# A change to a kernel

A Trainium2 kernel in Tile. Each change is traced through the code before it is run; then its result is given, and at the end why.

## The inputs

The reference program's inputs, by name, type and shape:

~~~text
L0_attn_x: float32 [2, 1024, 512]
L0_attn_Wqkv: float32 [512, 384]
L0_attn_bqkv: float32 [384]
L0_attn_Wo: float32 [128, 512]
L0_attn_bo: float32 [512]
L0_ffn_gate_qweight: int32 [64, 1376]
L0_ffn_gate_scales: float32 [4, 1376]
L0_ffn_gate_qzeros: int32 [4, 172]
L0_ffn_gate_g_idx: int32 [512]
L0_ffn_up_qweight: int32 [64, 1376]
L0_ffn_up_scales: float32 [4, 1376]
L0_ffn_up_qzeros: int32 [4, 172]
L0_ffn_up_g_idx: int32 [512]
L0_ffn_down_qweight: int32 [172, 512]
L0_ffn_down_scales: float32 [10, 512]
L0_ffn_down_qzeros: int32 [10, 64]
L0_ffn_down_g_idx: int32 [1376]
~~~

## The kernel

This version passes the check below. Parts that the changes do not touch are left out, as marked.

~~~python
import math
from contextlib import ExitStack
import concourse.bass as bass
import concourse.tile as tile
from concourse import mybir
from concourse.masks import make_identity
from concourse._compat import with_exitstack
F32 = mybir.dt.float32
F16 = mybir.dt.float16
BF16 = mybir.dt.bfloat16
I32 = mybir.dt.int32
AF = mybir.ActivationFunctionType
ALU = mybir.AluOpType
AX = mybir.AxisListType
PSUM = bass.MemoryType.PSUM
P = 128
PACK = 8
BITS = 4
MAXQ = 15
EPS = 1e-5
CB = 512
@with_exitstack
# ... lines 23 to 25 left out
):
    nc = tc.nc
    B, S, H = x.shape
    D = wo.shape[0]
    INTER = g_qw.shape[1]
    NTOK = B * S
    TB = 512
    NB = NTOK // TB
    TPB = TB // P
    KC = H // P
    FC = (INTER + P - 1) // P
    NCB = (INTER + CB - 1) // CB
    FPB = CB // P
    QT = S // P
    BPS = S // TB
    ISD = 1.0 / math.sqrt(D)
    def fw(fc):
        return min(P, INTER - fc * P)
    of = out.flatten_outer_dims()
    const = ctx.enter_context(tc.tile_pool(name="g_const", bufs=1))
    xnp = ctx.enter_context(tc.tile_pool(name="g_xnp", bufs=2))
    small = ctx.enter_context(tc.tile_pool(name="g_small", bufs=4))
    ps_mm = ctx.enter_context(tc.tile_pool(name="g_ps_mm", bufs=2, space=PSUM))
    ps_acc = ctx.enter_context(tc.tile_pool(name="g_ps_acc", bufs=2, space=PSUM))
    ps_tr = ctx.enter_context(tc.tile_pool(name="g_ps_tr", bufs=2, space=PSUM))
    wg = {}
    wu = {}
    for n in range(NCB):
        w = min(CB, INTER - n * CB)
        for kc in range(KC):
            wg[kc, n] = const.tile([P, w], F32, tag=f"wg{kc}_{n}", name=f"wg{kc}_{n}")
            wu[kc, n] = const.tile([P, w], F32, tag=f"wu{kc}_{n}", name=f"wu{kc}_{n}")
    wd = [const.tile([P, H], F32, tag=f"wd{fc}", name=f"wd{fc}") for fc in range(FC)]
    hG = [
        const.tile([P, min(4, FC - 4 * g), TB], F32, tag=f"hG{g}", name=f"hG{g}") for g in range((FC + 3) // 4)
    ]
    hT = [hG[fc // 4][:, fc % 4, :] for fc in range(FC)]
    wqkv_sb = const.tile([P, KC, 3 * D], F32, tag="wqkv", name="wqkv_sb")
    wo_sb = const.tile([P, H], F32, tag="wo", name="wo_sb")
    bo_sb = const.tile([P, H], F32, tag="bo", name="bo_sb")
    bqk_sb = const.tile([P, 2], F32, tag="bqk", name="bqk_sb")
    bv_sb = const.tile([P, D], F32, tag="bv", name="bv_sb")
    def norm_t(blk):
        mv = small.tile([P, TPB, 2], F32, tag="mv", name=f"mv_{blk}")
        for i in range(TPB):
            st = small.tile([P, 6], F32, tag="st", name=f"st_{blk}_{i}")
            nc.vector.bn_stats(st, xt[blk * TPB + i])
            nc.vector.bn_aggr(mv[:, i, :], st)
        ve = small.tile([P, TPB], F32, tag="ve", name=f"ve_{blk}")
        nc.vector.tensor_scalar(ve, mv[:, :, 1], EPS, None, ALU.add)
        sd = small.tile([P, TPB], F32, tag="sd", name=f"sd_{blk}")
        nc.scalar.activation(sd, ve, AF.Sqrt)
        r0 = small.tile([P, TPB], F32, tag="r0", name=f"r0_{blk}")
        nc.vector.reciprocal(r0, sd)
        t = small.tile([P, TPB], F32, tag="t", name=f"t_{blk}")
        nc.vector.tensor_mul(t, r0, r0)
        nc.vector.tensor_mul(t, t, ve)
        nc.vector.tensor_scalar(t, t, -0.5, 1.5, ALU.mult, ALU.add)
        r = small.tile([P, TPB], F32, tag="r", name=f"r_{blk}")
        nc.vector.tensor_mul(r, r0, t)
        xnT = xnp.tile([P, KC, TB], F32, tag="xnT", name=f"xnT_{blk}")
        for i in range(TPB):
            xn = xnp.tile([P, H], F32, tag="xn", name=f"xn_{blk}_{i}")
            nc.vector.tensor_scalar(
                xn, xt[blk * TPB + i], mv[:, i, 0:1], r[:, i : i + 1], ALU.subtract, ALU.mult
            )
            pt = ps_tr.tile([P, KC, P], F32, tag="tr", name=f"pt_{blk}_{i}")
            for kc in range(KC):
                nc.tensor.transpose(pt[:, kc, :], xn[:, kc * P : (kc + 1) * P], ident)
            nc.vector.tensor_copy(xnT[:, :, i * P : (i + 1) * P], pt)
        return xnT
    def gate_up(blk, xnT, dq=None):
        for fc in range(FC):
            w = fw(fc)
            n, c = fc // FPB, (fc % FPB) * P
            gu = ps_mm.tile([P, 2 * TB], F32, tag="mm", name=f"gu_{blk}_{fc}")
            for half, wt in ((0, wg), (1, wu)):
                for kc in range(KC):
# ... lines 104 to 109 left out
                    )
                if dq is not None:
                    dq(fc, half)
            sg = xnp.tile([P, TB], F32, tag="sg", name=f"sg_{blk}_{fc}")
            nc.scalar.activation(sg[:w], gu[:w, 0:TB], AF.Silu)
            nc.vector.tensor_mul(hT[fc][:w], sg[:w], gu[:w, TB : 2 * TB])
    def down(blk, store):
        for i in range(TPB):
            t = blk * TPB + i
            po = ps_acc.tile([P, H], F32, tag="acc", name=f"po_{blk}_{i}")
            for fc in range(FC):
# ... lines 121 to 127 left out
                )
            nc.vector.scalar_tensor_tensor(xt[t], po, 0.5, xt[t], ALU.mult, ALU.add)
            if store:
                nc.sync.dma_start(of[t * P : (t + 1) * P, :], xt[t])
    GW = {"g": (0, g_sc, g_qz, g_idx), "u": (32, u_sc, u_qz, u_idx), "d": (64, d_sc, d_qz, d_idx)}
    NG = {k: v[1].shape[0] for k, v in GW.items()}
    NP = 64 + NG["d"]
    with tc.tile_pool(name="g_dqc", bufs=1) as dqc, tc.tile_pool(name="g_dqp", bufs=2) as dqp:
        s_all = dqc.tile([NP, INTER], F32, tag="s_all", name="s_all")
        z_all = dqc.tile([NP, INTER], BF16, tag="z_all", name="z_all")
        oh = dqc.tile([NP, INTER], F32, tag="oh", name="oh")
        ohb = dqc.tile([NP, INTER], BF16, tag="ohb", name="ohb")
        sh = dqc.tile([P, 1], I32, tag="sh", name="sh")
        with tc.tile_pool(name="g_prep", bufs=1) as prep:
            qz = prep.tile([NP, INTER // PACK], I32, tag="qz", name="qz")
            idx = prep.tile([NP, INTER], I32, tag="idx", name="idx")
            neg = prep.tile([NP, INTER], F32, tag="neg", name="neg")
            gno = prep.tile([NP, 1], I32, tag="gno", name="gno")
            gnf = prep.tile([NP, 1], F32, tag="gnf", name="gnf")
            ng = prep.tile([NP, 1], F32, tag="ng", name="ng")
            ng1 = prep.tile([NP, 1], F32, tag="ng1", name="ng1")
            nc.vector.memset(idx, 0)
            nc.vector.memset(qz, 0)
            nc.gpsimd.memset(s_all, 0.0)
            nc.gpsimd.memset(gno, -1)
            nc.gpsimd.memset(ng, float(NG["g"]))
            nc.gpsimd.memset(ng[64:NP], float(NG["d"]))
            for p0, sc, zz, ix in GW.values():
                G, K = sc.shape[0], ix.shape[0]
                nc.sync.dma_start(idx[p0 : p0 + G, :K], ix.partition_broadcast(G))
                nc.sync.dma_start(qz[p0 : p0 + G, : zz.shape[1]], zz)
                nc.sync.dma_start(s_all[p0 : p0 + G, : sc.shape[1]], sc)
                nc.gpsimd.iota(gno[p0 : p0 + G], pattern=[[0, 1]], base=0, channel_multiplier=1)
            nc.vector.tensor_copy(gnf, gno)
            nc.vector.tensor_scalar(ng1, ng, -1.0, None, ALU.add)
            nc.gpsimd.iota(sh, pattern=[[0, 1]], base=0, channel_multiplier=1)
            nc.vector.tensor_scalar(sh, sh, PACK - 1, 2, ALU.bitwise_and, ALU.logical_shift_left)
            nc.vector.tensor_scalar(neg, idx, 0.0, ng, ALU.is_lt, ALU.mult)
            nc.vector.tensor_tensor(oh, idx, neg, ALU.add)
            nc.vector.tensor_scalar(oh, oh, 0.0, ng1, ALU.max, ALU.min)
            nc.vector.tensor_scalar(oh, oh, gnf, None, ALU.is_equal)
            nc.vector.tensor_copy(ohb, oh)
            zi = idx.rearrange("g (c j) -> g c j", j=PACK)
            for j in range(PACK):
                nc.vector.tensor_scalar(
                    zi[:, :, j], qz, BITS * j, MAXQ, ALU.logical_shift_right, ALU.bitwise_and
                )
            nc.vector.tensor_scalar(z_all, idx, 1.0, None, ALU.add)
        qws = {"g": g_qw, "u": u_qw, "d": d_qw}
        def dequant(which, kc, c0, dest):
# ... lines 178 to 183 left out
            raw = dqp.tile([P, CB], I32, tag="raw", name=f"raw_{nm}", bufs=2)
# ... lines 185 to 190 left out
            q = dqp.tile([P, CB], I32, tag="q", name=f"q_{nm}", bufs=1)
# ... lines 192 to 194 left out
            ps = ps_tr.tile([P, CB], F32, tag="tr", name=f"ps_{nm}")
            pz = ps_acc.tile([P, CB], F32, tag="acc", name=f"pz_{nm}")
# ... lines 197 to 203 left out
            qd = dqp.tile([P, CB], F32, tag="qd", name=f"qd_{nm}", bufs=1)
            nc.vector.tensor_tensor(qd[:rows, :w], q[:rows, :w], pz[:rows, :w], ALU.subtract)
            nc.vector.tensor_tensor(dest[:rows], qd[:rows, :w], ps[:rows, :w], ALU.mult)
        def col_block(n):
            return [
                lambda which=which, kc=kc, wt=wt: dequant(which, kc, n * CB, wt[kc, n])
                for which, wt in (("g", wg), ("u", wu))
                for kc in range(KC)
            ]
# ... lines 213 to 221 left out
        for fc in range(FC):
            slots.setdefault(2 * fc + 1, []).append(lambda fc=fc: dequant("d", fc, 0, wd[fc]))
        def dq_slot(fc, half):
            for work in slots.get(2 * fc + half, []):
                work()
        gate_up(0, xnT, dq_slot)
        nc.sync.dma_start(wqkv_sb, wqkv.rearrange("(kc p) f -> p kc f", p=P))
        nc.sync.dma_start(wo_sb, wo)
        nc.sync.dma_start(bo_sb, bo.partition_broadcast(P))
        nc.sync.dma_start(bv_sb, bqkv[2 * D : 3 * D].partition_broadcast(P))
        nc.sync.dma_start(bqk_sb, bqkv[0 : 2 * D].rearrange("(t p) -> p t", p=P))
    att_x = {}
    for blk in range(NB):
        if blk:
            gate_up(blk, xnT)
        if blk + 1 < NB:
            xnT = norm_t(blk + 1)
        else:
            for j in range(BPS):
                att_x[j] = norm_t(j)
        down(blk, False)
    with tc.tile_pool(name="g_att", bufs=1) as att, tc.tile_pool(name="g_attp", bufs=2) as attp:
        for b in range(B):
            b0 = b * BPS
            qT, kT, v = [], [], []
            for j in range(BPS):
                xa = att_x[b0 + j]
                for nm, col, dst in (("q", 0, qT), ("k", 1, kT)):
                    pq = ps_acc.tile([P, TB], F32, tag="acc", name=f"p{nm}_{b}_{j}")
# ... lines 251 to 258 left out
                    tt = att.tile([P, TB], F32, tag=f"{nm}{j}", name=f"{nm}T_{b}_{j}")
                    nc.vector.tensor_scalar(tt, pq, bqk_sb[:, col : col + 1], None, ALU.add)
                    dst.append(tt)
                pv = ps_acc.tile([P, TPB, D], F32, tag="acc", name=f"pv_{b}_{j}")
# ... lines 263 to 271 left out
                vt = att.tile([P, TPB, D], F32, tag=f"v{j}", name=f"v_{b}_{j}")
                for i in range(TPB):
                    nc.vector.tensor_tensor(vt[:, i, :], pv[:, i, :], bv_sb, ALU.add)
                v.append(vt)
            def scores(i):
                sc = ps_mm.tile([P, S], F32, tag="mm", name=f"sc_{b}_{i}")
                j, c = i // TPB, (i % TPB) * P
                for h in range(BPS):
                    nc.tensor.matmul(
                        sc[:, h * TB : (h + 1) * TB], qT[j][:, c : c + P], kT[h], start=True, stop=True
                    )
                mx = small.tile([P, 1], F32, tag="mx", name=f"mx_{b}_{i}")
                nc.vector.tensor_reduce(mx, sc, AX.X, ALU.max)
                nmx = small.tile([P, 1], F32, tag="nmx", name=f"nmx_{b}_{i}")
                nc.vector.tensor_scalar(nmx, mx, -ISD, None, ALU.mult)
                pr = attp.tile([P, S], F32, tag="pr", name=f"pr_{b}_{i}")
                sm = small.tile([P, 1], F32, tag="sm", name=f"sm_{b}_{i}")
                nc.scalar.activation(pr, sc, AF.Exp, bias=nmx, scale=ISD, accum_out=sm)
                rs = small.tile([P, 1], F32, tag="rs", name=f"rs_{b}_{i}", bufs=QT)
                nc.vector.reciprocal(rs, sm)
                xi = xt[b * QT + i]
                nc.gpsimd.tensor_tensor(xi, xi, bo_sb, ALU.add)
                return pr, rs
            def probs_t(i, pr):
                c = (i % TPB) * P
                for g in range(QT // 4):
                    pt = ps_tr.tile([P, 4, P], F32, tag="tr", name=f"ppt_{b}_{i}_{g}")
                    for kk in range(4):
                        kt = 4 * g + kk
                        nc.tensor.transpose(pt[:, kk, :], pr[:, kt * P : (kt + 1) * P], ident)
                    if g % 2:
                        nc.scalar.copy(hG[g][:, :, c : c + P], pt)
                    else:
                        nc.vector.tensor_copy(hG[g][:, :, c : c + P], pt)
            def attend(j, rss):
                po = ps_acc.tile([P, TB], F32, tag="acc", name=f"pav_{b}_{j}")
# ... lines 308 to 315 left out
                oT = attp.tile([P, TB], F32, tag="oT", name=f"oT_{b}_{j}")
                nc.vector.tensor_copy(oT, po)
                for i in range(TPB):
                    t = b * QT + j * TPB + i
                    pw = ps_acc.tile([P, H], F32, tag="acc", name=f"pw_{b}_{j}_{i}")
                    nc.tensor.matmul(pw, oT[:, i * P : (i + 1) * P], wo_sb, start=True, stop=True)
                    nc.vector.scalar_tensor_tensor(xt[t], pw, rss[i], xt[t], ALU.mult, ALU.add)
            state = {}
            for i in range(QT + 1):
                if i < QT:
                    state[i] = scores(i)
                if i == 2:
                    if b + 1 < B:
                        for j in range(BPS):
                            att_x[b0 + BPS + j] = norm_t(b0 + BPS + j)
                    else:
                        xnT = norm_t(0)
                if i > 0:
# ... lines 334 to 341 left out
SMIN, SMAX = 2.0**-14, 2.0**-6
XS = 2.0**10
HS = 2.0
QS = 2.0**4
WS = 2.0**10
OS = 2.0**-24
LNP = 14 * math.log(2.0)
class Fast:
    def __init__(self, tc, ins, out):
# ... lines 351 to 354 left out
        self.B, self.S, self.H = self.x.shape
# ... lines 356 to 358 left out
        self.KC = self.H // P
        self.FC = (self.INTER + P - 1) // P
        self.GD = self.d_sc.shape[0]
        self.NU = self.NTOK // 512
        self.blocks = [(0, 128), (128, 128), (256, 256), (512, 512), (1024, self.INTER - 1024)]
    def fw(self, fc):
        return min(P, self.INTER - fc * P)
    def load_x(self, p):
        xf = self.x.flatten_outer_dims()
        self.nc.sync.dma_start(
            self.xp[p], xf[2 * p * P : 2 * (p + 1) * P, :].rearrange("(t p) c -> p t c", p=P)
        )
    def before(self, const, ctx, dram):
        nc, tc = self.nc, self.tc
        KC, FC, H, INTER, GD = self.KC, self.FC, self.H, self.INTER, self.GD
        FCP = FC * P
        xf = self.x.flatten_outer_dims()
        pre = ctx.enter_context(tc.tile_pool(name="pre", bufs=1, side="right"))
        pps = ctx.enter_context(tc.tile_pool(name="pre_ps", bufs=1, space=PSUM))
        self.xp = [const.tile([P, 2, H], F32, tag=f"x{i}", name=f"x{i}") for i in range(self.NTOK // P // 2)]
        self.xt = [self.xp[i // 2][:, i % 2, :] for i in range(self.NTOK // P)]
        for i in range(4):
            eng = nc.sync if i % 2 == 0 else nc.scalar
            eng.dma_start(self.xt[i], xf[i * P : (i + 1) * P, :])
        NP = 64 + GD
        self.gw = {"g": (0, KC), "u": (32, KC), "d": (64, GD)}
        s_all = pre.tile([64, FCP], F32, name="s_all")
        qz = pre.tile([NP, INTER // PACK], I32, name="qz")
        nc.gpsimd.memset(qz, 0)
        nc.gpsimd.memset(s_all[:, INTER:FCP], 1.0)
        for k, z in (("g", self.g_qz), ("u", self.u_qz), ("d", self.d_qz)):
            p0, G = self.gw[k]
            nc.gpsimd.dma_start(qz[p0 : p0 + G, : z.shape[1]], z)
        raw0 = self.load_raw([("g", 0, 0), ("u", 0, 0)], self.blocks[0][1], pre, all_kc=True)
        for k, s in (("g", self.g_sc), ("u", self.u_sc)):
            p0, G = self.gw[k]
            nc.scalar.dma_start(s_all[p0 : p0 + G, :INTER], s)
        ga = pre.tile([P, 2, KC], I32, name="ga")
        gd = pre.tile([32, INTER // 32], I32, name="gd")
        nsc = INTER * KC // P
        nsd = GD * H // P
        sc = pre.tile([P, 3, nsc], F32, name="sc")
        nc.vector.memset(sc[:, 2, :], SMAX)
        flat = lambda s, p: s.rearrange("g c -> (g c)").rearrange("(p j) -> p j", p=p)
        nc.gpsimd.dma_start(ga[:, 0, :], self.g_idx.rearrange("(p j) -> p j", p=P))
        nc.gpsimd.dma_start(ga[:, 1, :], self.u_idx.rearrange("(p j) -> p j", p=P))
        nc.gpsimd.dma_start(gd, self.d_idx.rearrange("(p j) -> p j", p=32))
        nc.scalar.dma_start(sc[:, 0, :], flat(self.g_sc, P))
        nc.scalar.dma_start(sc[:, 1, :], flat(self.u_sc, P))
        nc.scalar.dma_start(sc[:, 2, 0:nsd], flat(self.d_sc, P))
        nr = (GD - 1) * H // P
        sa = pre.tile([P, nr], F32, name="sa")
        sb = pre.tile([P, nr], F32, name="sb")
        nc.scalar.dma_start(sa, flat(self.d_sc[0 : GD - 1, :], P))
        nc.scalar.dma_start(sb, flat(self.d_sc[1:GD, :], P))
        self.ident = const.tile([P, P], F32, tag="ident", name="ident")
        make_identity(nc, self.ident)
        self.sh = const.tile([P, 1], I32, tag="sh", name="sh")
        nc.gpsimd.iota(self.sh, pattern=[[0, 1]], base=0, channel_multiplier=1)
        nc.vector.tensor_scalar(self.sh, self.sh, PACK - 1, 2, ALU.bitwise_and, ALU.logical_shift_left)
        self.sel = const.tile([NP, GD, P], BF16, tag="sel", name="sel")
        for p0, G in self.gw.values():
            nc.scalar.copy(
                self.sel[p0 : p0 + G, 0:G, :],
                self.ident[p0 : p0 + G, p0 : p0 + G].unsqueeze(2).to_broadcast([G, G, P]),
            )
        self.z_all = const.tile([NP, INTER], BF16, tag="z_all", name="z_all")
        zi = pre.tile([NP, INTER // PACK, PACK], I32, name="zi")
        for j in range(PACK):
            nc.vector.tensor_scalar(zi[:, :, j], qz, BITS * j, MAXQ, ALU.logical_shift_right, ALU.bitwise_and)
        nc.vector.tensor_scalar(self.z_all, zi.rearrange("g c j -> g (c j)"), 1.0, None, ALU.add)
        self.small, self.f2, self.h2 = pre, pre, pre
        self.xT0 = const.tile([P, 2 * KC, 512], F16, tag="xT0", name="xT0")
        self.norm_t(0, "f0", self.xT0, first=True)
        ea = pre.tile([P, 2, KC], I32, name="ea")
        ed = pre.tile([32, INTER // 32], I32, name="ed")
        nc.gpsimd.iota(ea, pattern=[[0, 2], [1, KC]], base=0, channel_multiplier=KC)
        nc.gpsimd.iota(ed, pattern=[[1, INTER // 32]], base=0, channel_multiplier=INTER // 32)
        nc.vector.tensor_scalar(ea, ea, 7, None, ALU.logical_shift_right)
        nc.vector.tensor_scalar(ed, ed, 7, None, ALU.logical_shift_right)
        bad = pre.tile([P, 4], F32, name="bad")
        nea = pre.tile([P, 2, KC], F32, name="nea")
        ned = pre.tile([32, INTER // 32], F32, name="ned")
# ... lines 442 to 446 left out
        sq = pre.tile([P, 3 * nsc], F32, name="sq")
        scf = sc.rearrange("p a j -> p (a j)")
        nc.vector.tensor_tensor(sq, scf, scf, ALU.mult)
        lim = pre.tile([P, 2], F32, name="lim")
        nc.vector.tensor_reduce(lim[:, 0:1], sq, AX.X, ALU.min)
        nc.vector.tensor_reduce(lim[:, 1:2], sq, AX.X, ALU.max)
        nc.vector.tensor_scalar(bad[:, 2:3], lim[:, 0:1], SMIN * SMIN, None, ALU.is_lt)
        nc.vector.tensor_scalar(bad[:, 3:4], lim[:, 1:2], SMAX * SMAX, None, ALU.is_gt)
        b1 = pre.tile([P, 1], F32, name="b1")
        nc.vector.tensor_reduce(b1, bad, AX.X, ALU.max)
        ones = pre.tile([P, 1], F32, name="ones")
        nc.gpsimd.memset(ones, 1.0)
        pf = pps.tile([1, 1], F32, name="pf")
        nc.tensor.matmul(pf, b1, ones, start=True, stop=True)
        self.flag = const.tile([1, 1], I32, tag="flag", name="flag")
        nc.vector.tensor_copy(self.flag, pf)
        pst = [pps.tile([P, FC, KC], F32, name=f"pst{h}") for h in range(2)]
# ... lines 464 to 470 left out
        sT = pre.tile([P, 2, FC, KC], F32, name="sT")
        for h in range(2):
            nc.vector.tensor_copy(sT[:, h], pst[h])
        self.rho = const.tile([P, 2, FC, KC - 1], F32, tag="rho", name="rho")
        nc.vector.reciprocal(self.rho, sT[:, :, :, 1:KC])
        nc.vector.tensor_tensor(self.rho, self.rho, sT[:, :, :, 0 : KC - 1], ALU.mult)
        self.sF = const.tile([P, 2, FC], F32, tag="sF", name="sF")
        nc.vector.tensor_scalar(self.sF[:, 0, :], sT[:, 0, :, KC - 1], 1.0 / XS, None, ALU.mult)
        nc.vector.tensor_scalar(self.sF[:, 1, :], sT[:, 1, :, KC - 1], HS / XS, None, ALU.mult)
        w = self.blocks[0][1]
        self.iw = {}
        for kc in range(KC):
            self.iw[kc, 0] = const.tile([P, 2, w], F16, tag=f"iw{kc}_0", name=f"iw{kc}_0")
# ... lines 484 to 486 left out
        self.rd_d = dram.tile([P, nr], F32, name="rd_d")
        nc.scalar.dma_start(self.rd_d, sa)
    def norm_t(self, u, tag, xT, first=False):
        nc = self.nc
        mv = self.small.tile([P, 4, 2], F32, tag="mv", name=f"mv_{tag}")
        for i in range(4):
            st = self.small.tile([P, 6], F32, tag="st", name=f"st_{tag}_{i}", bufs=2)
            nc.vector.bn_stats(st, self.xt[4 * u + i])
            nc.vector.bn_aggr(mv[:, i, :], st)
        ve = self.small.tile([P, 4], F32, tag="ve", name=f"ve_{tag}")
        nc.vector.tensor_scalar(ve, mv[:, :, 1], EPS, None, ALU.add)
        y = self.small.tile([P, 4], F32, tag="y", name=f"y_{tag}")
        yi = self.small.tile([P, 4], I32, tag="yi", name=f"yi_{tag}")
        t = self.small.tile([P, 4], F32, tag="t", name=f"t_{tag}")
        nc.vector.tensor_scalar(yi, ve.bitcast(I32), 1, None, ALU.logical_shift_right)
        nc.vector.tensor_scalar(y.bitcast(I32), yi, -1.0, float(0x5F3759DF), ALU.mult, ALU.add)
        for n in range(3):
            nc.vector.tensor_tensor(t, y, y, ALU.mult)
            nc.vector.tensor_tensor(t, t, ve, ALU.mult)
            nc.vector.tensor_scalar(t, t, -0.5, 1.5, ALU.mult, ALU.add)
            nc.vector.scalar_tensor_tensor(y, y, XS if n == 2 else 1.0, t, ALU.mult, ALU.mult)
        for i in range(4):
            kw = dict(bufs=4) if first else {}
            xn = self.f2.tile([P, self.H], F32, tag="f2", name=f"xn_{tag}_{i}", **kw)
            nc.vector.tensor_scalar(
                xn, self.xt[4 * u + i], mv[:, i, 0:1], y[:, i : i + 1], ALU.subtract, ALU.mult
            )
            hl = self.h2.tile([P, 2, self.H], F16, tag="h2", name=f"hl_{tag}_{i}", **kw)
            nc.scalar.copy(hl[:, 0, :], xn)
            lo = nc.vector if first and i % 2 else nc.gpsimd
            lo.tensor_tensor(hl[:, 1, :], xn, hl[:, 0, :], ALU.subtract)
            nc.sync.dma_start(
                xT[:, :, i * P : (i + 1) * P], hl.rearrange("p a c -> p (a c)"), transpose=True
            )
    def load_raw(self, parts, w, pool, all_kc=False):
        nc = self.nc
        nm = "_".join(f"{k}{kc}_{c0}" for k, kc, c0 in parts)
        nk = self.KC if all_kc else 1
        if all_kc:
            raw = pool.tile([P, nk, 2, w], I32, tag="raw0", name=f"raw_{nm}")
        else:
            raw = pool.tile([P, 2, CB], I32, tag="raw", name=f"raw_{nm}", bufs=3)
        for j, (k, kc, c0) in enumerate(parts):
# ... lines 530 to 532 left out
            for n in range(nk):
# ... lines 534 to 537 left out
                )
                nc.sync.dma_start(raw[:, n, j] if all_kc else raw[:rows, j, :w], src)
        return raw
    def unpack(self, parts, w, raw, dest, pool, ps, **kw):
# ... lines 542 to 546 left out
        q = pool.tile([P, 2, CB if kw else w], I32, tag="q", name=f"q_{nm}", bufs=2)
        pz = [
            ps.tile([P, CB], F32, tag="gu", name=f"pz{j}_{nm}", bufs=4) for j in range(n)
# ... lines 550 to 565 left out
    def after(self, ctx):
        nc, tc = self.nc, self.tc
        KC, FC, H, INTER, GD, D = self.KC, self.FC, self.H, self.INTER, self.GD, self.D
        base = ctx.enter_context(tc.tile_pool(name="base", bufs=1))
        self.small = ctx.enter_context(tc.tile_pool(name="small", bufs=2))
        self.f2 = ctx.enter_context(tc.tile_pool(name="f2", bufs=5))
        self.h2 = ctx.enter_context(tc.tile_pool(name="h2", bufs=5))
        self.f4 = ctx.enter_context(tc.tile_pool(name="f4", bufs=2))
        self.xTp = ctx.enter_context(tc.tile_pool(name="xTp", bufs=2))
        self.qkp = ctx.enter_context(tc.tile_pool(name="qkp", bufs=3))
        self.ps = ctx.enter_context(tc.tile_pool(name="ps", bufs=2, space=PSUM))
        NU = self.NU
        self.rd = base.tile([P, GD - 1, H], F32, tag="rd", name="rd")
        self.sd9 = base.tile([P, H], F32, tag="sd9", name="sd9")
        for n, (c0, w) in enumerate(self.blocks):
            for kc in range(KC):
                if n:
                    self.iw[kc, n] = base.tile([P, 2, w], F16, tag=f"iw{kc}_{n}", name=f"iw{kc}_{n}")
        self.iwd2 = [
            base.tile([P, min(2, FC - f), H], F16, tag=f"iwd{f}", name=f"iwd{f}") for f in range(0, FC, 2)
        ]
        self.iwd = [self.iwd2[fc // 2][:, fc % 2, :] for fc in range(FC)]
        self.wq = base.tile([P, 2, KC, 3 * D], F16, tag="wq", name="wq")
        self.woh = base.tile([P, 2, H], F16, tag="woh", name="woh")
        self.bo_sb = base.tile([P, H], F32, tag="bo", name="bo_sb")
        self.bqk = base.tile([P, 2], F32, tag="bqk", name="bqk")
        self.bv = base.tile([P, D], F32, tag="bv", name="bv")
        self.scl = base.tile([P, 1], F32, tag="scl", name="scl")
        self.gam = base.tile([P, 1], F32, tag="gam", name="gam")
        xT = {("f", 0): self.xT0}
        def norm(k, u):
            t = self.xTp.tile([P, 2 * KC, 512], F16, tag="xT", name=f"xT_{k}{u}")
            self.norm_t(u, f"{k}{u}", t)
            xT[k, u] = t
        rd_row = self.rd_d.rearrange("p j -> (p j)")
        def load_rd(g):
            nc.sync.dma_start(self.rd[:, g, :], rd_row[g * H : (g + 1) * H].partition_broadcast(P))
        with tc.tile_pool(name="dq", bufs=1, side="right") as dq:
            def dq_parts(parts, w, dest):
                self.unpack(parts, w, self.load_raw(parts, w, dq), dest, dq, self.ps, cb=1)
            def dq_block(n):
                c0, w = self.blocks[n]
                for kc in range(KC):
                    dq_parts([("g", kc, c0), ("u", kc, c0)], w, self.iw[kc, n])
            def dq_down(f):
                dq_parts([("d", fc, 0) for fc in range(f, min(f + 2, FC))], H, self.iwd2[f // 2])
# ... lines 612 to 614 left out
            def hook0(fc):
                if fc % 2 == 0 and fc + 2 < FC:
                    dq_down(fc + 2)
                if fc < GD - 2:
                    load_rd(fc + 1)
                if fc in (0, 1, 4):
                    dq_block({0: 2, 1: 3, 4: 4}[fc])
                if fc == 2:
                    self.load_x(2)
                    self.load_x(3)
                    nc.sync.dma_start(self.sd9, self.d_sc[GD - 1, :].partition_broadcast(P))
                    nc.vector.tensor_scalar(self.sd9, self.sd9, 0.5 / HS, None, ALU.mult)
                if fc == 5:
                    norm("f", 1)
            self.ffn(0, xT["f", 0], "a", hook0)
        with tc.tile_pool(name="wp", bufs=1, side="right") as wp:
            def hook1(fc):
                if fc == 0:
                    self.load_x(4)
                    self.load_x(5)
                if fc == 2:
                    self.weights(wp)
                if fc == 5:
                    norm("f", 2)
            self.ffn(1, xT["f", 1], "a", hook1)
        with tc.tile_pool(name="att", bufs=2, side="right") as self.att:
            def hook2(fc):
                if fc == 0:
                    self.load_x(6)
                    self.load_x(7)
                if fc == 1:
                    norm("a", 0)
                if fc == 4:
                    self.qkv(0, xT["a", 0])
                    norm("f", 3)
            self.ffn(2, xT["f", 2], "a", hook2)
            def hook3(fc):
                if fc == 1:
                    norm("a", 1)
                if fc == 5:
                    self.qkv(1, xT["a", 1])
                if fc == 6:
                    norm("a", 2)
            self.ffn(3, xT["f", 3], "a", hook3)
            S, A = self.scores, self.attend
            S(0, 0)
            norm("a", 3)
            S(0, 1)
            self.qkv(2, xT["a", 2])
            A(0, 0)
            S(0, 2)
            A(0, 1)
            S(0, 3)
            self.qkv(3, xT["a", 3])
            norm("s", 0)
            A(0, 2)
            S(1, 0)
            A(0, 3)
            S(1, 1)
            norm("s", 1)
            A(1, 0)
            S(1, 2)
            A(1, 1)
            S(1, 3)
            A(1, 2)
            def hook4(fc):
                if fc == 0:
                    A(1, 3)
                if fc == 5:
                    norm("s", 2)
            self.ffn(0, xT["s", 0], "b", hook4)
        for u in range(1, NU):
            self.ffn(u, xT["s", u], "b", lambda fc: norm("s", u + 1) if fc == 5 and 2 <= u + 1 < NU and ("s", u + 1) not in xT else None)
    def ffn(self, u, xT, ph, hook):
        nc = self.nc
        KC, FC, H, GD = self.KC, self.FC, self.H, self.GD
        pd = []
        for p in range(2):
            pd.append(self.ps.tile([P, 2, H], F32, tag="d", name=f"pd_{ph}{u}_{p}"))
        for fc in range(FC):
            w = self.fw(fc)
            n = next(i for i, (c0, cw) in enumerate(self.blocks) if c0 <= fc * P < c0 + cw)
            c = fc * P - self.blocks[n][0]
            nm = f"{ph}{u}_{fc}"
            gu = [self.ps.tile([P, 512], F32, tag="gu", name=f"gu{h}_{nm}", bufs=4) for h in range(2)]
            for kc in range(KC):
                for h in range(2):
                    for part in range(2):
                        nc.tensor.matmul(
                            gu[h][:w],
                            self.iw[kc, n][:, h, c : c + w],
                            xT[:, part * KC + kc, :],
                            start=(kc == 0 and part == 0),
                            stop=(part == 1),
                            skip_group_check=True,
                        )
                    if kc < KC - 1:
                        r = self.rho[:w, h, fc, kc : kc + 1]
                        if h == 0 or kc == 0:
                            nc.scalar.mul(gu[h][:w], gu[h][:w], r)
                        else:
                            nc.vector.tensor_scalar(gu[h][:w], gu[h][:w], r, None, ALU.mult)
            sg = self.f2.tile([P, 512], F32, tag="f2", name=f"sg_{nm}")
            nc.scalar.activation(sg[:w], gu[0][:w], AF.Silu, scale=self.sF[:w, 0, fc : fc + 1])
# ... lines 719 to 721 left out
            hh = self.h2.tile([P, 2, 512], F16, tag="h2", name=f"hh_{nm}")
            nc.scalar.copy(hh[:w, 0, :], sg[:w])
            nc.gpsimd.tensor_tensor(hh[:w, 1, :], sg[:w], hh[:w, 0, :], ALU.subtract)
            for p in range(2):
                for t in range(2):
                    for part in range(2):
                        nc.tensor.matmul(
                            pd[p][:, t, :],
                            hh[:w, part, (2 * p + t) * P : (2 * p + t + 1) * P],
                            self.iwd[fc][:w],
                            start=(fc == 0 and part == 0),
                            stop=(part == 1),
                            skip_group_check=True,
                        )
                if fc < GD - 1:
                    nc.vector.tensor_tensor(
                        pd[p], pd[p], self.rd[:, fc, :].unsqueeze(1).to_broadcast([P, 2, H]), ALU.mult
                    )
            if hook is not None:
                hook(fc)
        of = self.out.flatten_outer_dims()
        for p in range(2):
            y = self.f4.tile([P, 2, H], F32, tag="f4", name=f"y_{ph}{u}_{p}")
            nc.vector.tensor_tensor(y, pd[p], self.sd9.unsqueeze(1).to_broadcast([P, 2, H]), ALU.mult)
            xp = self.xp[2 * u + p]
            nc.gpsimd.tensor_tensor(xp, xp, y, ALU.add)
            if ph == "b":
                r0 = (4 * u + 2 * p) * P
                nc.sync.dma_start(of[r0 : r0 + 2 * P, :].rearrange("(t p) c -> p t c", p=P), xp)
    def weights(self, wp):
        nc, tc = self.nc, self.tc
        KC, H, D = self.KC, self.H, self.D
        nc.sync.dma_start(self.bo_sb, self.bo.partition_broadcast(P))
        nc.sync.dma_start(self.bv, self.bqkv[2 * D : 3 * D].partition_broadcast(P))
        nc.sync.dma_start(self.bqk, self.bqkv[0 : 2 * D].rearrange("(t p) -> p t", p=P))
        w32 = wp.tile([P, KC, 3 * D], F32, name="w32")
        wo32 = wp.tile([P, H], F32, name="wo32")
        nc.sync.dma_start(w32, self.wqkv.rearrange("(kc p) f -> p kc f", p=P))
        nc.sync.dma_start(wo32, self.wo)
        b3 = wp.tile([P, 3], F32, name="b3")
        nc.sync.dma_start(b3, self.bqkv.rearrange("(t p) -> p t", p=P))
        wf = w32.rearrange("p k f -> p (k f)")
        mm = wp.tile([P, 6], F32, name="mm")
# ... lines 765 to 767 left out
        nc.vector.tensor_reduce(mm[:, 3:4], b3, AX.X, ALU.min)
        nc.vector.tensor_scalar(mm[:, 2:4], mm[:, 2:4], 1.0 / 512, None, ALU.mult)
        nc.vector.tensor_reduce(mm[:, 4:5], wo32, AX.X, ALU.max)
        nc.vector.tensor_reduce(mm[:, 5:6], wo32, AX.X, ALU.min)
        mn = wp.tile([P, 6], F32, name="mn")
        nc.vector.tensor_scalar(mn, mm, -1.0, None, ALU.mult)
        nc.vector.tensor_tensor(mm, mm, mn, ALU.max)
        m2 = wp.tile([P, 2], F32, name="m2")
        nc.vector.tensor_reduce(m2[:, 0:1], mm[:, 0:4], AX.X, ALU.max)
        nc.vector.tensor_reduce(m2[:, 1:2], mm[:, 4:6], AX.X, ALU.max)
        pm = self.ps.tile([P, 512], F32, tag="gu", name="pm", bufs=4)
        nc.tensor.transpose(pm[:2, 0:P], m2, self.ident)
        m1 = wp.tile([2, 1], F32, name="m1")
        nc.vector.tensor_reduce(m1, pm[:2, 0:P], AX.X, ALU.max)
        nc.vector.tensor_scalar(m1, m1, 2.0**-40, 2.0**40, ALU.max, ALU.min)
        pw = wp.tile([2, 2], F32, name="pw")
        nc.vector.tensor_scalar(
            pw[:, 0:1].bitcast(I32), m1.bitcast(I32), 0x7F800000, None, ALU.bitwise_and
        )
        nc.vector.tensor_scalar(
            pw[:, 1:2].bitcast(I32), pw[:, 0:1].bitcast(I32), -1.0, float(0x7F000000), ALU.mult, ALU.add
        )
        dg = wp.tile([2, 2, 2], F32, name="dg")
        for j in range(2):
            nc.vector.tensor_scalar(dg[:, j, :], self.ident[:2, :2], pw[:, j : j + 1], None, ALU.mult)
        on2 = wp.tile([2, P], F32, name="on2")
        nc.vector.memset(on2, 1.0)
        pn = self.ps.tile([P, 512], F32, tag="gu", name="pn", bufs=4)
        nc.tensor.matmul(pn[:, 0:4], on2, dg.rearrange("p a b -> p (a b)"), start=True, stop=True)
        ms = wp.tile([P, 4], F32, name="ms")
        nc.vector.tensor_copy(ms, pn[:, 0:4])
        inv = wp.tile([P, 2], F32, name="inv")
        nc.vector.tensor_scalar(inv, ms[:, 2:4], WS, None, ALU.mult)
        wqf = self.wq.rearrange("p a k f -> p a (k f)")
        nc.scalar.mul(wqf[:, 0, :], wf, inv[:, 0:1])
# ... lines 803 to 811 left out
        nc.vector.tensor_tensor(self.scl, ms[:, 0:1], ms[:, 0:1], ALU.mult)
        nc.vector.tensor_scalar(self.scl, self.scl, 1.0 / math.sqrt(D) / QS / QS, None, ALU.mult)
        nc.vector.tensor_tensor(self.gam, ms[:, 0:1], ms[:, 1:2], ALU.mult)
        nc.vector.tensor_scalar(self.gam, self.gam, 1.0 / (QS * OS * WS), None, ALU.mult)
    PARTS = ((0, 0), (0, 1), (1, 0))
    def qkv(self, u, xa):
        nc = self.nc
        KC, D = self.KC, self.D
        sq = QS / (XS * WS)
        qk = self.qkp.tile([P, 2, 2, 512], F16, tag="qk", name=f"qk_{u}")
        vv = self.qkp.tile([P, 2, 4, D], F16, tag="vv", name=f"vv_{u}", bufs=4)
        if u == 0:
            self.qk, self.vv = {}, {}
        self.qk[u], self.vv[u] = qk, vv
        for c in range(2):
            pq = self.ps.tile([P, 512], F32, tag="gu", name=f"pq_{u}_{c}", bufs=4)
            for kc in range(KC):
                for a, m in self.PARTS:
                    nc.tensor.matmul(
                        pq,
                        self.wq[:, a, kc, c * D : (c + 1) * D],
                        xa[:, m * KC + kc, :],
                        start=(kc == 0 and a == 0 and m == 0),
                        stop=(kc == KC - 1 and a == 1),
                    )
            t = self.f2.tile([P, 512], F32, tag="f2", name=f"tq_{u}_{c}")
            nc.vector.tensor_scalar(t, pq, sq, self.bqk[:, c : c + 1], ALU.mult, ALU.add)
            nc.scalar.copy(qk[:, c, 0, :], t)
            nc.gpsimd.tensor_tensor(qk[:, c, 1, :], t, qk[:, c, 0, :], ALU.subtract)
        pv = self.ps.tile([P, 4, D], F32, tag="gu", name=f"pv_{u}", bufs=4)
        for i in range(4):
            for kc in range(KC):
                for a, m in self.PARTS:
                    nc.tensor.matmul(
                        pv[:, i, :],
                        xa[:, a * KC + kc, i * P : (i + 1) * P],
                        self.wq[:, m, kc, 2 * D : 3 * D],
                        start=(kc == 0 and a == 0 and m == 0),
                        stop=(kc == KC - 1 and a == 1),
                    )
        t = self.f2.tile([P, 4, D], F32, tag="f2", name=f"tv_{u}")
        nc.vector.scalar_tensor_tensor(
            t, pv, sq, self.bv.unsqueeze(1).to_broadcast([P, 4, D]), ALU.mult, ALU.add
        )
        nc.scalar.copy(vv[:, 0], t)
        nc.gpsimd.tensor_tensor(vv[:, 1], t, vv[:, 0], ALU.subtract)
        for p in range(2):
            xp = self.xp[2 * u + p]
            nc.gpsimd.tensor_tensor(xp, xp, self.bo_sb.unsqueeze(1).to_broadcast([P, 2, self.H]), ALU.add)
    def scores(self, b, p):
        nc = self.nc
        S, QT = self.S, self.S // P
        pT = self.att.tile([P, 2 * QT, 2 * P], F16, tag="pT", name=f"pT_{b}_{p}", bufs=3)
        if b == 0 and p == 0:
            self.pT, self.rs = {}, {}
        self.pT[b, p] = pT
        for t in range(2):
            i = 2 * p + t
            qu = self.qk[2 * b + i // 4]
            sc = self.ps.tile([P, 2, 512], F32, tag="d", name=f"sc_{b}_{i}")
            for a, m in self.PARTS:
                for h in range(2):
                    nc.tensor.matmul(
                        sc[:, h, :],
                        qu[:, 0, a, (i % 4) * P : (i % 4 + 1) * P],
                        self.qk[2 * b + h][:, 1, m, :],
                        start=(a == 0 and m == 0),
                        stop=(a == 1),
                        skip_group_check=True,
                    )
            scf = sc.rearrange("p h t -> p (h t)")
            mx = self.small.tile([P, 1], F32, tag="mx", name=f"mx_{b}_{i}")
            nc.vector.tensor_reduce(mx, scf, AX.X, ALU.max)
            nmx = self.small.tile([P, 1], F32, tag="nmx", name=f"nmx_{b}_{i}")
            nc.vector.tensor_scalar(nmx, mx, self.scl, -1.0, ALU.mult, ALU.mult)
            nc.vector.tensor_scalar(nmx, nmx, LNP, None, ALU.add)
            pr = self.f4.tile([P, S], F32, tag="f4", name=f"pr_{b}_{i}")
            sm = self.small.tile([P, 1], F32, tag="sm", name=f"sm_{b}_{i}")
            nc.scalar.activation(pr, scf, AF.Exp, bias=nmx, scale=self.scl, accum_out=sm)
            rs = self.small.tile([P, 1], F32, tag="rs", name=f"rs_{b}_{i}", bufs=QT)
            nc.vector.reciprocal(rs, sm)
            nc.vector.tensor_scalar(rs, rs, self.gam, None, ALU.mult)
            self.rs[b, i] = rs
            ph = self.att.tile([P, 2, S], F16, tag="ph", name=f"ph_{b}_{i}", bufs=2)
            nc.scalar.copy(ph[:, 0, :], pr)
            nc.gpsimd.tensor_tensor(ph[:, 1, :], pr, ph[:, 0, :], ALU.subtract)
            nc.sync.dma_start(pT[:, :, t * P : (t + 1) * P], ph.rearrange("p a s -> p (a s)"), transpose=True)
    def attend(self, b, p):
        nc = self.nc
        QT = self.S // P
        pT = self.pT[b, p]
        po = self.ps.tile([P, 2 * P], F32, tag="gu", name=f"po_{b}_{p}", bufs=4)
        for kt in range(QT):
            for a, m in self.PARTS:
                nc.tensor.matmul(
                    po,
                    self.vv[2 * b + kt // 4][:, a, kt % 4, :],
                    pT[:, m * QT + kt, :],
                    start=(kt == 0 and a == 0 and m == 0),
                    stop=(kt == QT - 1 and a == 1),
                )
        oh = self.h2.tile([P, 2, 2 * P], F16, tag="h2", name=f"oh_{b}_{p}")
        nc.scalar.activation(oh[:, 0, :], po, AF.Copy, scale=OS)
        nc.vector.scalar_tensor_tensor(oh[:, 1, :], po, OS, oh[:, 0, :], ALU.mult, ALU.subtract)
        for t in range(2):
            i = 2 * p + t
            pw = self.ps.tile([P, self.H], F32, tag="gu", name=f"pw_{b}_{i}", bufs=4)
            for a, m in self.PARTS:
                nc.tensor.matmul(
                    pw,
                    oh[:, a, t * P : (t + 1) * P],
                    self.woh[:, m, :],
                    start=(a == 0 and m == 0),
                    stop=(a == 1),
                )
            xi = self.xt[b * QT + i]
            nc.vector.scalar_tensor_tensor(xi, pw, self.rs[b, i], xi, ALU.mult, ALU.add)
def macaron_block(tc, *args):
    nc = tc.nc
    ins, out = args[:-1], args[-1]
    with tc.tile_pool(name="const", bufs=1) as const, tc.tile_pool(
        name="dram", bufs=1, space=bass.MemoryType.DRAM
    ) as dram:
# ... lines 935 to 941 left out
        with cmp.Else():
            for p in range(2, len(fast.xp)):
                fast.load_x(p)
            general_block(tc, *args, fast.xt, fast.ident)
_INS = [
    "L0_attn_x", "L0_attn_Wqkv", "L0_attn_bqkv", "L0_attn_Wo", "L0_attn_bo",
# ... lines 948 to 951 left out
_OUTS = [((2, 1024, 512), "float32")]
def kernel(**inputs):
# ... lines 954 to 960 left out
    for name in _INS:
        a = _np.ascontiguousarray(inputs[name])
        arrays[f"in_{name}_dram"] = a
        args.append(nc.dram_tensor(f"in_{name}_dram", a.shape, _mybir.dt.from_np(a.dtype), kind="ExternalInput").ap())
    for i, (shape, dtype) in enumerate(_OUTS):
        dt = _mybir.dt.from_np(_np.dtype(dtype))
        args.append(nc.dram_tensor(f"out_{i}_dram", shape, dt, kind="ExternalOutput").ap())
# ... lines 968 to 973 left out
~~~

## The check

Each version is built for the chip and then run in the instruction-level simulator with its race detector on. The run must end, and the outputs must be finite and agree with the reference within bounds. A version can fail by a data race, a semaphore race, a deadlock, NaN or inf, wrong values, a read of memory that it has not written, or a refusal by the build. The simulator fills memory that was never written with NaN and refuses most reads of bytes that still belong to an earlier tile. Tile gives a tile its slot at its first write; tiles of one tag take their slots in the order in which the code first writes them, while other ready work may be reordered; a deadlock over slots is found when the kernel is built.

## Change 1, to the kernel above

~~~diff
--- before.py
+++ after.py
@@ -593,8 +593,8 @@
         self.scl = base.tile([P, 1], F32, tag="scl", name="scl")
         self.gam = base.tile([P, 1], F32, tag="gam", name="gam")
         xT = {("f", 0): self.xT0}
-        def norm(k, u):
-            t = self.xTp.tile([P, 2 * KC, 512], F16, tag="xT", name=f"xT_{k}{u}")
+        def norm(k, u, t=None):
+            t = t if t is not None else self.xTp.tile([P, 2 * KC, 512], F16, tag="xT", name=f"xT_{k}{u}")
             self.norm_t(u, f"{k}{u}", t)
             xT[k, u] = t
         rd_row = self.rd_d.rearrange("p j -> (p j)")
@@ -624,68 +624,52 @@
                     self.load_x(3)
                     nc.sync.dma_start(self.sd9, self.d_sc[GD - 1, :].partition_broadcast(P))
                     nc.vector.tensor_scalar(self.sd9, self.sd9, 0.5 / HS, None, ALU.mult)
-                if fc == 5:
-                    norm("f", 1)
             self.ffn(0, xT["f", 0], "a", hook0)
+            norm("f", 1)
         with tc.tile_pool(name="wp", bufs=1, side="right") as wp:
-            def hook1(fc):
-                if fc == 0:
-                    self.load_x(4)
-                    self.load_x(5)
-                if fc == 2:
-                    self.weights(wp)
-                if fc == 5:
-                    norm("f", 2)
-            self.ffn(1, xT["f", 1], "a", hook1)
+            self.load_x(4)
+            self.load_x(5)
+            self.load_x(6)
+            self.load_x(7)
+            self.ffn(1, xT["f", 1], "a")
+            norm("f", 2)
+            self.weights(wp)
         with tc.tile_pool(name="att", bufs=2, side="right") as self.att:
-            def hook2(fc):
-                if fc == 0:
-                    self.load_x(6)
-                    self.load_x(7)
-                if fc == 1:
-                    norm("a", 0)
-                if fc == 4:
-                    self.qkv(0, xT["a", 0])
-                    norm("f", 3)
-            self.ffn(2, xT["f", 2], "a", hook2)
-            def hook3(fc):
-                if fc == 1:
-                    norm("a", 1)
-                if fc == 5:
-                    self.qkv(1, xT["a", 1])
-                if fc == 6:
-                    norm("a", 2)
-            self.ffn(3, xT["f", 3], "a", hook3)
+            self.ffn(2, xT["f", 2], "a")
+            norm("f", 3)
+            self.ffn(3, xT["f", 3], "a")
+            norm("a", 0)
+            self.qkv(0, xT["a", 0])
+            norm("a", 1, self.xT0)
+            self.qkv(1, xT["a", 1])
+            norm("a", 2)
             S, A = self.scores, self.attend
             S(0, 0)
-            norm("a", 3)
             S(0, 1)
             self.qkv(2, xT["a", 2])
             A(0, 0)
+            norm("a", 3)
             S(0, 2)
             A(0, 1)
             S(0, 3)
             self.qkv(3, xT["a", 3])
-            norm("s", 0)
             A(0, 2)
             S(1, 0)
             A(0, 3)
+            norm("s", 0, self.xT0)
             S(1, 1)
-            norm("s", 1)
             A(1, 0)
             S(1, 2)
             A(1, 1)
+            norm("s", 1)
             S(1, 3)
             A(1, 2)
-            def hook4(fc):
-                if fc == 0:
-                    A(1, 3)
-                if fc == 5:
-                    norm("s", 2)
-            self.ffn(0, xT["s", 0], "b", hook4)
-        for u in range(1, NU):
-            self.ffn(u, xT["s", u], "b", lambda fc: norm("s", u + 1) if fc == 5 and 2 <= u + 1 < NU and ("s", u + 1) not in xT else None)
-    def ffn(self, u, xT, ph, hook):
+            A(1, 3)
+        for u in range(NU):
+            self.ffn(u, xT["s", u], "b")
+            if 2 <= u + 1 < NU:
+                norm("s", u + 1)
+    def ffn(self, u, xT, ph, hook=None):
         nc = self.nc
         KC, FC, H, GD = self.KC, self.FC, self.H, self.GD
         pd = []
@@ -744,7 +728,8 @@
             y = self.f4.tile([P, 2, H], F32, tag="f4", name=f"y_{ph}{u}_{p}")
             nc.vector.tensor_tensor(y, pd[p], self.sd9.unsqueeze(1).to_broadcast([P, 2, H]), ALU.mult)
             xp = self.xp[2 * u + p]
-            nc.gpsimd.tensor_tensor(xp, xp, y, ALU.add)
+            for t in range(2):
+                nc.gpsimd.tensor_tensor(xp[:, t, :], xp[:, t, :], y[:, t, :], ALU.add)
             if ph == "b":
                 r0 = (4 * u + 2 * p) * P
                 nc.sync.dma_start(of[r0 : r0 + 2 * P, :].rearrange("(t p) c -> p t c", p=P), xp)
@@ -855,9 +840,9 @@
         )
         nc.scalar.copy(vv[:, 0], t)
         nc.gpsimd.tensor_tensor(vv[:, 1], t, vv[:, 0], ALU.subtract)
-        for p in range(2):
-            xp = self.xp[2 * u + p]
-            nc.gpsimd.tensor_tensor(xp, xp, self.bo_sb.unsqueeze(1).to_broadcast([P, 2, self.H]), ALU.add)
+        for i in range(4):
+            xi = self.xt[4 * u + i]
+            nc.gpsimd.tensor_tensor(xi, xi, self.bo_sb, ALU.add)
     def scores(self, b, p):
         nc = self.nc
         S, QT = self.S, self.S // P
~~~

### Trace

1. The hunks, in order.
 - `norm(k, u, t=None)` takes an optional destination, else a slot of `xTp`, tag `xT`, bufs 2.
 - `hook0` loses `norm("f", 1)`, which now follows `ffn(0)` inside `dq`.
 - The `wp` section issues `load_x(4..7)`, then `ffn(1)`, `norm("f", 2)`, `weights(wp)`.
 - The `att` section has no hooks; norms and qkv sit between calls. `norm("a", 1)` and `norm("s", 0)` write `self.xT0`. `A(1, 3)` comes before the pool closes.
 - The "b" loop is `for u in range(NU)`, with `norm("s", u + 1)` after each ffn if `2 <= u + 1 < NU`.
 - `ffn` gets `hook=None`.
 - The GpSimd residual add in `ffn` becomes two [P, 512] halves.
 - The `bo` add in `qkv` becomes four adds on `self.xt[4 * u + i]`.

2. Slots of tag `xT`. First writes run in this order: f1, f2, f3, a0, a2, a3, s1, s2, s3; a1 and s0 take none. With two slots: f1→0, f2→1, f3→0, a0→1, a2→0, a3→1, s1→0, s2→1, s3→0. Does each one's predecessor have its last reader earlier in the trace?
 - f3 needs f1's reader `ffn(1)`, traced earlier.
 - a0 needs `ffn(2)`, which reads f2: earlier.
 - a2 needs `ffn(3)`: earlier.
 - a3 needs `qkv(0, ...)`: earlier.
 - s1 needs `qkv(2)`: traced before `A(0, 0)`.
 - s2 needs `qkv(3)`: earlier.
 - s3 needs `ffn(1, xT["s", 1], "b")`: earlier.
 
 No tile waits for a reader that is issued after it, so this tag gives no cycle.

3. Reuse of `xT0`. It is [P, 2*KC, 512] F16 in `const`, the same shape as the pool tile. It is first written by `self.norm_t(0, "f0", self.xT0, first=True)` and read by `self.ffn(0, xT["f", 0], "a", hook0)`. Is any reader of old contents left when a1 overwrites it? The entry `("f", 0)` is read only by that ffn, traced long before. Then `qkv(1)` reads a1 and `norm("s", 0, self.xT0)` comes later, after `A(0, 3)`. The reader of s0 is `ffn(0, xT["s", 0], "b")`. Each norm writes `xT[:, :, i * P : (i + 1) * P]` for i = 0..3, which covers columns 0..511, so nothing stale survives. These are overwrites of one tracked tile: Tile records the matmul reads and makes the four DMAs wait. The tile is made outside the conditional and outlives the Fast branch; the printed `general_block(tc, *args, fast.xt, fast.ident)` does not receive it.

4. Transposing DMAs. Do the moved norms put two transpose streams in flight? Both uses in the printed code, in `norm_t` and `scores`, are `nc.sync.dma_start(..., transpose=True)`. The Trainium skill states that transposes issued from SP are one stream, and the danger needs two different ones. Closed.

5. Values of the residual, unit 0. `ffn(0)` "a" updates xp[0], xp[1]; `norm("a", 0)` reads them; `qkv(0)` adds `bo`; `A(0, 0)` and `A(0, 1)` update xt[0..3]; `norm("s", 0)` is after `A(0, 3)`. Right. Unit 1: `norm("a", 1)` precedes `qkv(1)`; `A(0, 2)`, `A(0, 3)` touch xt[4..7]; `norm("s", 1)` follows. Unit 2: `norm("a", 2)` is before `qkv(2)`, and xt[8..11] are touched by `A(1, 0)`, `A(1, 1)`, before `norm("s", 2)`, which is after `ffn(1)` "b". Unit 3: does `norm("a", 3)` still precede the bias of `qkv(3)`? It is traced between `A(0, 0)` and `S(0, 2)`, while `qkv(3)` follows `S(0, 3)`. `A(1, 2)`, `A(1, 3)` both precede `norm("s", 3)`.

6. The last loop with NU = 2048/512 = 4. u=0: u+1=1, no norm, as s1 exists. u=1: norm s2. u=2: norm s3. u=3: 4 < 4 fails. Every `xT["s", u]` exists when it is looked up.

7. Inputs and constants. `load_x(2)` and `load_x(3)` stay in `hook0` at fc 2, before `norm("f", 1)`. `load_x(4..7)` precede `norm("f", 2)` and `norm("f", 3)`; xp[6], xp[7] have no other writer at that point. `self.wq`, `self.bqk`, `self.bv`, `self.bo_sb` and `self.scl` come from `weights(wp)`, traced before `qkv(0)`. `wp` stays open for that call. `self.small`, `f2`, `h2` were rebound at the start of `after`, so the norms outside the right-side pools do not use freed ones.

8. Attention slots. `pT` has bufs=3. `S(0, 3)` takes the slot of (0,0), whose reader `A(0, 0)` is earlier. `S(1, 0)` needs `A(0, 1)`, `S(1, 1)` needs `A(0, 2)`, `S(1, 2)` needs `A(0, 3)`, `S(1, 3)` needs `A(1, 0)`: all earlier. `qk` has bufs=3: qk3 takes qk0's slot, read last by `S(0, 3)`, before `qkv(3)`. `vv` has 4 for four units. `rs` has QT=8 slots: `rs[1, 0]` replaces `rs[0, 0]`, read in `A(0, 0)`, and `rs[1, 7]` replaces one read in `A(0, 3)`. `A(1, 3)` reads `self.pT[1, 3]` while `att` is open.

9. PSUM. Tag `d` is 4 KiB x 2 = 4 banks, tag `gu` 2 KiB x 4 = 4 banks; total 8, unchanged. An ffn holds both `d` slots until its `y` reads. Is a `scores` call now inside an ffn? No, all `S` calls stand between ffns, and no hook takes `d`. In `weights`, `pm` and `pn` take `gu` after the ffn has finished with its own. The printed accumulation flags are not edited.

10. Split adds. `nc.gpsimd.tensor_tensor(xp[:, t, :], xp[:, t, :], y[:, t, :], ALU.add)`: t=0 and t=1 cover [P, 2, 512], all SBUF F32, legal for GpSimd, which has PSUM forbidden. The store of `xp` reads both halves, so it depends on two GpSimd instructions, tracked on the tile. Could a second GpSimd add read what another Q7 core is writing? The halves are disjoint in the free dimension and each core keeps its own 16 partitions. For `qkv`, `self.xt[4 * u + i]` is `self.xp[i // 2][:, i % 2, :]`; u=3, i=3 gives xt[15], half 1 of xp[7], as before. `bo_sb` is [P, H], matching. The VectorE update in `attend` of the same `xi` comes later and Tile orders it across engines.

11. Names and arguments. `if hook is not None: hook(fc)` admits the default. In `ffn`, reusing `t` as a loop variable in the tail clobbers nothing read afterwards: `r0` uses `u` and `p`, and the rearrange string has its own t. Parts of `after`, `attend` and `weights` are left out; the rest of the dequantisation schedule around `hook0` is not shown, but the diff does not touch it.

12. Weighing. No slot cycle, stale read or misordered residual was found. Space only shrinks or stays, since no tile is added. The riskiest new access is the rewriting of `xT0` by `norm("a", 1, self.xT0)` and again by `norm("s", 0, self.xT0)`; it closes because `self.qkv(1, xT["a", 1])` is traced between the two, and the old reader `ffn(0, xT["f", 0], ...)` before both. The forecast is that the version passes.

Verdict before the run: it passes the check (chance of passing: 93 in 100).

### Result

The version passed the check.

## Why change 1 passed

A near version read memory that it had not written, or went out of bounds:

~~~text
RuntimeError: Attempt to read data for sbuf tensor x4_70 (id: 10) accessed memory that's uninitialized
~~~

From that version to this one:

~~~diff
--- before.py
+++ after.py
@@ -628,10 +628,10 @@
             norm("f", 1)
         with tc.tile_pool(name="wp", bufs=1, side="right") as wp:
-            self.ffn(1, xT["f", 1], "a")
-            norm("f", 2)
             self.load_x(4)
             self.load_x(5)
             self.load_x(6)
             self.load_x(7)
+            self.ffn(1, xT["f", 1], "a")
+            norm("f", 2)
             self.weights(wp)
         with tc.tile_pool(name="att", bufs=2, side="right") as self.att:
~~~

`norm("f", 2)` calls `norm_t` with u = 2, which reads `self.xt[4 * u + i]` for i = 0..3, that is xt[8..11]. By `self.xt = [self.xp[i // 2][:, i % 2, :] ...]` these are the halves of xp[4] and xp[5], whose tiles are named `x4` and `x5`.

Their first writers on this path are `self.load_x(4)` and `self.load_x(5)`. The old `hook1` issued them at fc == 0, ahead of its `norm("f", 2)` at fc == 5. With the hook gone, the order of plain calls has to keep that, and this version puts all four loads ahead of `self.ffn(1, xT["f", 1], "a")` and the norm.

The near version traced the norm first and the loads after it. Its message names `x4_70` as uninitialized: likely the `bn_stats` read of xt[8], though the message names no instruction. The lines that differ are exactly this order.

The rule is the check's: in most reads, such as this one of `x4`, memory never written may not be read. Tile orders accesses from the trace, so a read traced before its only writer gets no wait on that write; the load is instead a later overwrite.

Unit 3 is covered too, since xp[6] and xp[7] are loaded before `norm("f", 3)`. The other moved pieces also hold: `xT0` is rewritten only after its readers are traced, and each "a" norm precedes its unit's `bo` add, while each "s" norm follows it.

The trace in hindsight. The forecast was right. Step 7 decided it: "`load_x(4..7)` precede `norm("f", 2)` and `norm("f", 3)`" is the order that the near version broke, although the step did not name x4 as the first tile at risk. Step 12 ranked the `xT0` rewrites as riskiest. The recount agrees for the nine uses of tag `xT`, the pT, qk and rs slots, the 4 + 4 PSUM banks and NU = 4. The pass settles for the simulator the doubts over `xT0`, the slot cycles and the order of norm and bias; it settles nothing about the chip. Step 11 rightly set aside the left-out lines around `hook0`, and no step rested on a guess.

To carry over. When loads are lifted out of per-iteration hooks into straight calls, work out through the index views (`xt[i]` to `xp[i // 2]`) which tiles each moved norm reads, and confirm that their `load_x` is traced before it.
